# Modulated transformer layer with windowed grouped attention and top-2 routed experts

A Trainium2 kernel in raw Bass, and a series of changes to it. Each change is traced through the code, then its result is given.

The kernel runs a software pipeline of slots that PE, ACT, Vector and Pool each walk in their own program, beside a program of the sync queue, and these programs are ordered against each other only by semaphores. In each slot PE fills one of two ring banks per entry of `RING` (normalized inputs, keys, values, queries, router work), ACT, Vector and Pool empty and rotate them, and ACT and Vector split operands into a high and a low float16 part. Slots 0 to 63 also start one attention unit each, which goes through scores, softmax, transposed probabilities, attention and output projection. Slots below 0 prepare the attention weights, begin the modulation gates and fill the opening entries, and several buffers such as `stage` serve more than one purpose in turn. Tokens are then scattered to expert regions, 40 row blocks go through the experts, and the two weighted results are added back.

## The inputs

The reference program's inputs, by name, type and shape:

~~~text
L0_attn_x: float32 [2, 1024, 256]
L0_attn_Wq: float32 [256, 2048]
L0_attn_bq: float32 [2048]
L0_attn_Wk: float32 [256, 512]
L0_attn_bk: float32 [512]
L0_attn_Wv: float32 [256, 512]
L0_attn_bv: float32 [512]
L0_attn_Wo: float32 [2048, 256]
L0_attn_bo: float32 [256]
L0_ffn_w_gate: float32 [256, 8]
L0_ffn_w1: float32 [8, 256, 512]
L0_ffn_w3: float32 [8, 256, 512]
L0_ffn_w2: float32 [8, 512, 256]
L0_c: float32 [2, 256]
L0_wmod: float32 [256, 1536]
~~~

## The kernel

This version passes the check below. Parts that the changes do not touch are left out, as marked.

~~~python
import math
from contextlib import ExitStack
import numpy as np
import concourse.bass as bass
from concourse import mybir
from concourse.alu_op_type import AluOpType as ALU
B, S, E = 2, 1024, 256
NQ, NKV, HD = 16, 4, 128
HG = NQ // NKV
WINDOW = 64
NX, TOPK, INNER = 8, 2, 512
SOFTCAP, EPS = 30.0, 1e-5
P = 128
EC = E // P
TILES = S // P
ALL = B * TILES
TOKENS = B * S
HALF = TILES // 2
W_SCALE = 64.0
P_SCALE = 64.0
K_SCALE = 1.0 / math.sqrt(HD)
MASKED = -1e30
REGION = TOKENS + P
ROWS = NX * REGION + P
UNUSED_ROW = NX * REGION
SLOTS = 40
ROW = 2 * E + 2
SKIP = TOPK * TOKENS
HALVES = ALL // HALF
PER_HALF = NKV * HALF
UNITS = HALVES * PER_HALF
FIRST_SLOT, LAST_SLOT = -11, (HALVES - 1) * PER_HALF + 33
Q_AHEAD = 6
def ring_entries():
    at = {}
    for i, pair in enumerate([[("ln", 0, 0), ("ln", 0, 1)]]
                             + [[("k", 0, 2 * i), ("k", 0, 2 * i + 1)] for i in range(2)]
                             + [[("v", 0, 2 * i), ("v", 0, 2 * i + 1)] for i in range(2)]
                             + [[("q", 2 * i, 0), ("q", 2 * i + 1, 0)] for i in range(3)]):
        at[i - 9 if i else -10] = pair
    for k in range(UNITS - Q_AHEAD):
        at[k] = [("q", k + Q_AHEAD, 0)]
    for H in range(1, HALVES):
        first = PER_HALF * H
        for kind, slots in (("ln", (-17, -16)), ("v", (-13, -12, -11, -10)), ("k", (-7, -5, -4, -3))):
            for j, d in enumerate(slots):
                at.setdefault(first + d, []).append((kind, H, j))
    for H in range(HALVES):
        for d, e in ((23, ("lt", H, 0)), (24, ("lt", H, 1)), (26, ("lg", H, 0)), (30, ("rk", H, 0))):
            at.setdefault(PER_HALF * H + d, []).append(e)
    return at
RING = ring_entries()
assert max(map(len, RING.values())) <= 2
ORDER = [e for k in sorted(RING) for e in RING[k]]
ENTRIES = len(ORDER)
NTH = {e: n for n, e in enumerate(ORDER)}
VAL_AT = {e: n for n, e in enumerate(e for e in ORDER if e[0] == "v")}
ROPED = [e for e in ORDER if e[0] in "qk"]
SPLIT = [e for e in ORDER if e[0] in ("q", "k", "ln")]
NSPLIT = len(SPLIT)
ON_POOL = [e for k in sorted(RING) for e in RING[k] if e[0] in "qk" and k >= 0 and (e[0] == "k" or len(RING[k]) == 1)]
ON_VECTOR = [e for e in ROPED if e not in ON_POOL]
NZ, NA = 3, 4
NORMS = sorted([(FIRST_SLOT, "in", 0)] + [(PER_HALF * H - (19 if H == 1 else 22), "in", H) for H in range(1, HALVES)]
               + [(PER_HALF * H + 20, "out", H) for H in range(HALVES)])
NORM_AT = {slot: n for n, (slot, _, _) in enumerate(NORMS)}
X_ORDER = [0, 1, 2, 3, 4, 5, 6, 8, 10, 11, 12, 7, 9] + list(range(13, 3 * NX))
SPLIT_X = {59: [0], 60: [1], 61: [2], 62: [3], 63: [4], 64: [5, 6], 65: [7, 8], 66: [9, 10], 68: [11],
           69: [12, 13, 14], 73: [15, 16, 17]}
LATE_X = 18
assert sorted(X_ORDER) == list(range(3 * NX)) and sum(SPLIT_X.values(), []) == list(range(LATE_X))
ROPE_IN = 16 * 5
SMALL_IN = 16 * 11
POOL_READY = 7
def layer_kernel(nc, x, wq, bq, wk, bk, wv, bv, wo, bo, w_gate, w1, w3, w2, c_t, wmod,
# ... lines 76 to 78 left out
    ACT = mybir.ActivationFunctionType
    X = mybir.AxisListType.X
    routed = nc.dram_tensor("routed", [ROWS, ROW], f16).ap()
    results = nc.dram_tensor("results", [TOPK * TOKENS, E], f32).ap()
    with ExitStack() as ctx:
        def sb(name, shape, dt):
            return ctx.enter_context(nc.sbuf_tensor(name, shape, dt))
        def sem(name):
            return ctx.enter_context(nc.semaphore(name))
        PER_X = 6 * 1024
        region = sb("region", [P, NX * PER_X], f16)
        taken = [0]
        def carve(cols):
            at = taken[0]
            taken[0] += cols
            assert taken[0] <= NX * PER_X
            return region[:, at:at + cols]
# ... lines 96 to 99 left out
        KEYS = WINDOW + S
# ... lines 101 to 146 left out
        G = [P, HALF, NX]
# ... lines 148 to 170 left out
        NST = 8
        def xst(n):
            return (stage, xstage, arot_stage, q_stage)[n % NST // 2][:, n % 2, :]
# ... lines 174 to 188 left out
        PAIRS = ALL // 2
        pair = region[:, 0:PAIRS * TOPK * 2 * E * 2].bitcast(f32).rearrange(
            "p (a k t n) -> p a k t n", a=PAIRS, k=TOPK, t=2)
        def bank(name):
            return ctx.enter_context(nc.psum_tensor(name, [P, 512], f32))
# ... lines 194 to 296 left out
        def slot_list():
            return range(FIRST_SLOT, LAST_SLOT + 1)
        def norm_in(H):
            return xn if H == 0 else stage[:, 0, :].rearrange("p (t n) -> p t n", t=HALF)
        def tail_at(k, d):
            return next((H for H in range(HALVES) if k == PER_HALF * H + d), None)
        SPLIT_AT = {e: n for n, e in enumerate(SPLIT)}
        ROPED_AT = {e: n for n, e in enumerate(ROPED)}
        def rotated(e):
            return (s_rotated_pool, ON_POOL.index(e) + 1) if e in ON_POOL else (s_rotated, ON_VECTOR.index(e) + 1)
        def bias_of(e):
            kind, i, j = e
            return (i % PER_HALF) // HALF * HG + i % HG if kind == "q" else NQ + j
        def dest(e, s):
            kind, i, j = e
            src = arot[:, SPLIT_AT[e] % NA, :]
            if kind == "q":
                return (q_s[:, i // 4 % 2, s, :, i % 4, :], src.rearrange("p (t q) -> p t q", q=64))
            if kind == "k":
                return keys[:, j, s, WINDOW + 512 * (i % 2):WINDOW + 512 * (i % 2 + 1)], src
            return hT[:, s, j, 512 * (i % 2):512 * (i % 2 + 1)], src
        @block.sync
        def _(sp):
# ... lines 320 to 322 left out
            wmod_v = wmod.rearrange("(c p) n -> p c n", p=P)
            sp.dma_start(wmod_s[:, :, 0:512], wmod_v[:, :, 0:512]).then_inc(s_cols_in, 16)
            sp.dma_start(ident_f[:, :], ident).then_inc(s_ident_in, 16)
            sp.dma_start(wk_f, wk.rearrange("(c p) n -> p c n", p=P)).then_inc(s_wkv_in[0], 16)
# ... lines 327 to 330 left out
            sp.dma_start(wq_f, wq.rearrange("(c p) n -> p c n", p=P)).then_inc(s_wq_in, 16)
            sp.dma_start(wmod_s[:, :, 512:1536], wmod_v[:, :, 512:1536]).then_inc(s_wmod_in, 16)
            for dst, src in ((masks[:, :, :].bitcast(u16), mask_t), (ident_h[:, :], ident16),
                             (ident_b[:, :].bitcast(u16), identb),
# ... lines 335 to 343 left out
            for i in range(4):
                if i >= 2:
                    sp.wait_ge(s_wo_lo, i - 1)
                sp.dma_start(stage[:, i % 2, :].rearrange("p (h n) -> p h n", h=4),
                             wo[4 * i * HD:4 * (i + 1) * HD, :].rearrange("(h p) n -> p h n", p=P)
# ... lines 349 to 377 left out
            for e in range(NX):
                row = nc.sync.value_load(counts_i[0:1, e:e + 1], min_val=0, max_val=ROWS - P)
                sp.dma_start(routed[bass.ds(row, P), :], pad[:, :]).then_inc(s_pads_written, 16)
            sp.wait_ge(s_routed_rows, HALVES * TOPK * HALF * 16)
            sp.wait_ge(s_pads_written, 16 * (NX + 1))
            sp.wait_ge(s_slots_ready, 1)
            sp.wait_ge(s_expert_lo, 3 * NX - 2)
            def load_slot(i, a, first):
                row = nc.sync.value_load(slot_ri[0:1, bass.ds(i * 4 + a, 1)] if not isinstance(i, int)
                                         else slot_ri[0:1, a:a + 1], min_val=0, max_val=ROWS - P)
                if not first:
                    sp.wait_ge(s_y_written[a % 2], (i * 2 + a // 2 - 1) * 16)
                sp.dma_start(x_rows[:, a, :], routed[bass.ds(row, P), :]).then_inc(s_slot_in[a], 16)
            for a in range(4):
                load_slot(0, a, True)
            with sp.Fori(1, SLOTS // 4) as i:
                for a in range(4):
                    load_slot(i, a, False)
            for a in range(2):
                sp.wait_ge(s_y_written[a], SLOTS // 2 * 16)
            res_v = results.rearrange("(k t p) n -> p k t n", k=TOPK, p=P)
            out_v = out.rearrange("(t p) n -> p t n", p=P)
            for n in range(PAIRS):
                for k in range(TOPK):
                    sp.dma_start(pair[:, n, k, :, :], res_v[:, k, 2 * n:2 * n + 2, :]).then_inc(s_pair_in[n], 16)
            for n in range(PAIRS):
                sp.wait_ge(s_summed_up, n + 1)
# ... lines 405 to 407 left out
        def _(pe):
            mm = nc.tensor.matmul
            def three(out_ap, lhs, rhs, first, last):
                mm(out_ap, lhs(0), rhs(0), start=first, stop=False)
                mm(out_ap, lhs(0), rhs(1), start=False, stop=False)
                return mm(out_ap, lhs(1), rhs(0), start=False, stop=last)
            pe.wait_ge(s_cols_in, 16)
            pe.wait_ge(s_silu_done, 1)
            for v in range(4):
                for c in range(EC):
                    last = mm(score[0][:, B * v:B * (v + 1)], wmod_s[:, c, v * P:(v + 1) * P], silu_c[:, c, :],
                              start=(c == 0), stop=(c == EC - 1))
            last.then_inc(s_mod_cols, 1)
            def modulation():
                pe.wait_ge(s_wmod_in, 16)
                pe.wait_ge(s_wide_done, 1)
                for bb in range(B):
                    for half in range(2):
                        for c in range(EC):
                            last = mm((t_ps, o_ps, y_ps[0], y_ps[1])[2 * bb + half][:, :], wide_c[:, c, bb, :],
                                      wmod_s[:, c, 512 * (half + 1):512 * (half + 2)],
                                      start=(c == 0), stop=(c == EC - 1))
                        last.then_inc(s_mod_wide, 1)
            def entry(e):
                kind, i, j = e
                n = NTH[e]
                bank = ring[n % 2]
                if n >= 2:
                    pe.wait_ge(s_ring_freed, n - 1)
                if kind == "ln":
                    if i == 0:
                        pe.wait_ge(s_ident_in, 16)
                    pe.wait_ge(s_normed, i + 1)
                    for t in range(HALF):
                        last = nc.tensor.transpose(bank[:, t * P:(t + 1) * P], norm_in(i)[:, t, j * P:(j + 1) * P],
                                                   ident_f[:, :])
                elif kind in "kq":
                    half = i if kind == "k" else i // PER_HALF
                    cols = slice(half % 2 * 512, (half % 2 + 1) * 512)
                    if kind == "k":
                        w, at = wk_s, j * HD
                        if e == ("k", 0, 0):
                            pe.wait_ge(s_wkv_lo, 1)
                    else:
                        w, at = wq_s, bias_of(e) * HD
                        if i == 0:
                            pe.wait_ge(s_wq_lo, 2 * EC)
                    pe.wait_ge(s_split_lo, SPLIT_AT[("ln", half, 1)] + 1)
                    for c in range(EC):
                        last = three(bank[:, :], lambda s: w[:, s, c, at:at + HD],
                                     lambda s: hT[:, s, c, cols], c == 0, c == EC - 1)
                elif kind == "v":
                    at = (i % 2 * HALF + j) * P
                    rows = slice(at, at + P)
                    if e == ("v", 0, 0):
                        pe.wait_ge(s_wkv_lo, 2)
                    pe.wait_ge(s_split_lo, SPLIT_AT[("ln", i, 1)] + 1)
                    for c in range(EC):
                        last = three(bank[:, :], lambda s: hT[:, s, c, rows], lambda s: wv_s[:, s, c, :],
                                     c == 0, c == EC - 1)
                elif kind == "lt":
                    pe.wait_ge(s_h2_done, i + 1)
                    for t in range(2):
                        for c in range(EC):
                            last = nc.tensor.transpose(bank[:, (2 * t + c) * P:(2 * t + c + 1) * P],
                                                       xn[:, 2 * j + t, c * P:(c + 1) * P], ident_f[:, :])
                elif kind == "lg":
                    pe.wait_ge(s_ring_freed, NTH[("lt", i, 1)] + 1)
                    for t in range(HALF):
                        for c in range(EC):
                            at = (2 * (t % 2) + c) * P
                            last = mm(bank[:, t * NX:(t + 1) * NX], h2T[:, t // 2, at:at + P], wg_s[:, c, :],
                                      start=(c == 0), stop=(c == EC - 1))
                else:
                    pe.wait_ge(s_shifted_s, i + 1)
                    width = (HALF + 1) * NX
                    mm(bank[:, 0:width], lower_h[:, :], chosen[:, :, :].rearrange("p t n -> p (t n)"),
                       start=True, stop=False)
                    for t in range(HALF):
                        m = HALF - t
                        last = mm(bank[:, (t + 1) * NX:width].rearrange("p (t n) -> p t n", n=NX), ones_h[:, :],
                                  chosen[:, t:t + 1, :].to_broadcast([P, m, NX]), start=False, stop=(m == 1))
                last.then_inc(s_ring_filled, 1)
            def where(k):
                h = k // PER_HALF
                return h, k // HALF % NKV, HALF * (h % 2) + k % HALF
            def scores(k):
                h, g, t = where(k)
                if k >= 2:
                    pe.wait_ge(s_exped, k - 1)
                if k == 0:
                    pe.wait_ge(s_small_in, SMALL_IN)
                    pe.wait_ge(s_pool_ready, POOL_READY)
                if k % 4 == 0:
                    need = max(SPLIT_AT[("q", k + 3, 0)], SPLIT_AT[("k", h, g)])
                    pe.wait_ge(s_split_lo, need + 1)
                bank = score[k % 2]
                mm(bank[:, :], ident_b[:, :], masks[:, 1 if t == 0 else 0, :], start=True, stop=False)
                for blk in range(2):
                    for hp in range(2):
                        cols = bank[:, (2 * blk + hp) * P:(2 * blk + hp + 1) * P]
                        def kk(s):
                            if blk:
                                at = WINDOW + t * P
                                return keys[:, g, s, at:at + P]
                            v = keys[:, g, s, 0:P]
                            return bass.AP(v.tensor, v.offset + WINDOW + t * P,
                                           [list(v.ap[0]), [-WINDOW, 2], [1, WINDOW]])
                        def qq(s):
                            return q_s[:, k // 4 % 2, s, 2 * (t % HALF) + blk, 2 * hp:2 * hp + 2, :].rearrange(
                                "p h q -> p (h q)")
                        mm(cols, qq(0), kk(0), start=False, stop=False)
                        mm(cols, qq(0), kk(1), start=False, stop=False)
                        last = mm(cols, qq(1), kk(0), start=False, stop=(blk == 1 and hp == 1))
                last.then_inc(s_scored, 1)
            def transposed(k):
                pe.wait_ge(s_normalized, k + 1)
                if k == 0:
                    pe.wait_ge(s_wide_taken, 4)
                if k >= 1:
                    pe.wait_ge(s_pT_lo, k)
                for j in range(4):
                    last = nc.tensor.transpose(t_ps[:, j * P:(j + 1) * P], probs[:, k % 2, j, :], ident_f[:, :])
                last.then_inc(s_probs_t, 1)
            def attend(k):
# ... lines 533 to 536 left out
                if k % PER_HALF == 0:
                    pe.wait_ge(s_vals_crossed[h % 2], (h // 2 + 1) * 64)
                o_v = o_ps[:, :].rearrange("p (h n) -> p h n", h=HG)
                for blk in range(2):
                    v = vals_of[blk]
# ... lines 542 to 546 left out
            def project(k):
                h, g, t = where(k)
                u = k % 4
                pe.wait_ge(s_att_lo, k + 1)
                if h >= 1 and g == 0 and u % 2 == 0:
                    pe.wait_ge(s_y_taken, 2 * h - 1 + u // 2)
                if k == 0:
                    pe.wait_ge(s_wo_lo, 4)
                cols = y_ps[u // 2][:, (u % 2) * E:(u % 2 + 1) * E]
                for n in range(HG):
                    for i, (sa, sw) in enumerate(((0, 0), (0, 1), (1, 0))):
                        last = mm(cols, att[:, k % 2, sa, n, :], wo_s[:, sw, g * HG + n, :],
                                  start=(g == 0 and n == 0 and i == 0 and u % 2 == 0),
                                  stop=(g == 3 and n == 3 and i == 2), skip_group_check=True)
                last.then_inc(s_projected, 1)
            for k in slot_list():
                if k == -5:
                    modulation()
                if 0 <= k < UNITS:
                    scores(k)
                for e in RING.get(k, ()):
                    entry(e)
                if 0 <= k - 1 < UNITS:
                    transposed(k - 1)
                if 0 <= k - 2 < UNITS:
                    attend(k - 2)
                if 0 <= k - 3 < UNITS:
                    project(k - 3)
            pe.wait_ge(s_expert_lo, 3 * NX)
            pe.wait_ge(s_slots_ready, 1)
            x_ps, it_ps, d_ps = ring[0], t_ps, o_ps
            x_ps_h = x_ps[:, :].bitcast(f16)
            def rows_t(s, i, a, first):
                pe.wait_ge(s_slot_in[a], (i + 1) * 16)
                if not first:
# ... lines 582 to 586 left out
            def up(s, a, early):
                e = nc.tensor.value_load(slot_xi[0:1, bass.ds(s, 1)] if not isinstance(s, int)
                                         else slot_xi[0:1, s:s + 1], min_val=0, max_val=NX - 1)
                pe.wait_ge(s_xT_done, s + 1)
                if not early:
                    pe.wait_ge(s_inner_done, s - 1)
                for w, (bank, done) in enumerate(((score[a % 2], s_up_ps), (y_ps[a % 2], s_gate_ps))):
                    for c in range(EC):
                        last = three(bank[:, :], lambda q: xT[:, a % 2, (2 * q + c) * P:(2 * q + c + 1) * P],
# ... lines 596 to 606 left out
            def down(s, a, first):
# ... lines 608 to 616 left out
                last.then_inc(s_down_ps, 1)
            def slot(i, a, head):
                s = i * 4 + a
                rows_t(s, i, a, head and a == 0)
                if not head or a >= 2:
                    down(s - 2, a - 2, head and a == 2)
                if not head or a >= 1:
                    inner_t(s - 1, a - 1, head and a == 1)
                up(s, a, head and a < 2)
# ... lines 626 to 634 left out
        def _(act):
            A = nc.scalar.activation
            act.wait_ge(s_c_in, 16)
            A(silu_c[:, :, :], c_s[:, :, :], ACT.Silu).then_inc(s_silu_done, 1)
            def split_wkv(i):
                act.wait_ge(s_wkv_in[i], 16)
                A((wk_s, wv_s)[i][:, 0], (wk_f, wv_f)[i], ACT.Copy, scale=(W_SCALE * K_SCALE, W_SCALE)[i]
                  ).then_inc(s_wkv_hi, 1)
            def split_wq(c):
                if c == 0:
                    act.wait_ge(s_wq_in, 16)
                for n in range(2):
                    A(wq_s[:, 0, c, n * 1024:(n + 1) * 1024], wq_f[:, c, n * 1024:(n + 1) * 1024],
                      ACT.Copy, scale=W_SCALE).then_inc(s_wq_hi, 1)
            def split_wo(i):
                act.wait_ge(s_wo_in[i % 2], 16 * (i // 2 + 1))
                A(wo_s[:, 0, 4 * i:4 * (i + 1), :], stage[:, i % 2, :].rearrange("p (h n) -> p h n", h=4),
                  ACT.Copy, scale=W_SCALE).then_inc(s_wo_hi, 1)
            split_wkv(0)
            split_wkv(1)
            act.wait_ge(s_scaled_bias, 1)
            def split_expert(n):
# ... lines 657 to 666 left out
                at = m // 3 * PER_X + m % 3 * 2048
                A(region[:, at:at + 1024], xst(n), ACT.Copy, scale=W_SCALE).then_inc(s_expert_hi, 1)
            def swap(e):
                r, n = ROPED_AT[e], NTH[e]
# ... lines 671 to 679 left out
            for k in slot_list():
                if 0 <= k - 2 < UNITS:
                    u = k - 2
                    act.wait_ge(s_probs_t, u + 1)
                    if u >= 2:
                        act.wait_ge(s_att_ps, u - 1)
                    A(pT[:, u % 2, 0, :], t_ps[:, :], ACT.Copy, scale=P_SCALE).then_inc(s_pT_hi, 1)
                if 0 <= k - 3 < UNITS:
                    u = k - 3
# ... lines 689 to 694 left out
                if 0 <= k < UNITS:
# ... lines 696 to 701 left out
                    last.then_inc(s_exped, 1)
                for e in RING.get(k, ()):
                    if e[0] in "qk":
                        swap(e)
                    elif e[0] == "v":
                        act.wait_ge(s_ring_filled, NTH[e] + 1)
                        if e[1] >= 2:
                            act.wait_ge(s_att_ps, PER_HALF * (e[1] - 1))
                            if e[1] % 2 == 0 and e[2] == 3:
                                act.wait_ge(s_att_ps, PER_HALF * (e[1] - 1) + 1)
                        A(vals[:, 0, e[1] % 2 * HALF + e[2], :], ring[NTH[e] % 2][:, :], ACT.Copy,
                          scale=1 / W_SCALE).then_inc(s_val_hi, 1)
                for e in RING.get(k - 1, ()):
                    if e in SPLIT_AT:
                        if e[0] == "ln":
                            act.wait_ge(s_ring_freed, NTH[e] + 1)
                        else:
                            turned_sum, value = rotated(e)
                            act.wait_ge(turned_sum, value)
                        if e[0] == "q" and e[1] >= 8:
                            act.wait_ge(s_scored, e[1] // 4 * 4 - 4)
                        if e[0] == "k" and e[1] >= 2:
                            last_use = (PER_HALF * (e[1] - 1) + HALF * e[2] if e[1] % 2 == 0
                                        else PER_HALF * (e[1] - 2) + HALF * e[2] + 3)
                            act.wait_ge(s_scored, last_use + 1)
                        dst, src = dest(e, 0)
                        A(dst, src, ACT.Copy).then_inc(s_split_hi, 1)
                if k in (-9, -8):
                    split_wq(k + 9)
                if -7 <= k < -3:
                    split_wo(k + 7)
                if k == -4:
                    for bb in range(B):
                        for v in range(2):
                            act.wait_ge(s_mod_wide, 2 * bb + v + 1)
                            A(gates[:, 2 * v:2 * v + 2, bb, :],
                              (t_ps, o_ps, y_ps[0], y_ps[1])[2 * bb + v][:, :].rearrange("p (v n) -> p v n", v=2),
                              ACT.Copy).then_inc(s_wide_taken, 1)
                h = tail_at(k, 23)
                if h is not None:
                    act.wait_ge(s_h2_done, h + 1)
                    if h:
                        act.wait_ge(s_routed_rows, h * 128)
                    A(pay[:, :, 0:E], xn[:, :, :], ACT.Copy).then_inc(s_pay_hi, 1)
                h = tail_at(k, 27)
                if h is not None:
                    act.wait_ge(s_ring_freed, NTH[("lg", h, 0)] + 1)
                    A(capped[:, :, :], logit[:, :, :], ACT.Tanh, scale=1 / SOFTCAP).then_inc(s_capped_s, 1)
                h = tail_at(k, 30)
                if h is not None:
# ... lines 752 to 755 left out
            for n in range(LATE_X, 3 * NX):
                split_expert(n)
            def inner_hi(s, a, early):
                act.wait_ge(s_innerT_ps, s + 1)
                if not early:
                    act.wait_ge(s_down_ps, s - 1)
                A(innerT[:, a % 2, 0, :], t_ps[:, :], ACT.Copy).then_inc(s_innerT_hi, 1)
            def result(s, half, a, early):
                act.wait_ge(s_down_ps, s + 1)
                if not early:
                    act.wait_ge(s_y_written[a % 2], half * 16)
                A(y_s[:, a % 2, :], o_ps[:, 0:E], ACT.Copy, scale=1 / W_SCALE).then_inc(s_y_out, 1)
            def slot(i, a, head):
                s = i * 4 + a
                if not head or a >= 1:
                    inner_hi(s - 1, a - 1, head and a < 3)
                if not head or a >= 2:
                    result(s - 2, i * 2 + a // 2 - 1, a - 2, head)
                act.wait_ge(s_up_ps, s + 1)
                if not head or a >= 2:
                    act.wait_ge(s_inner_done, s - 1)
                A(silu_g[:, a % 2, :], score[a % 2][:, :], ACT.Silu, scale=1 / W_SCALE
                  ).then_inc(s_silu_g_done, 1)
            for a in range(4):
                slot(0, a, True)
            with act.Fori(1, SLOTS // 4) as i:
                for a in range(4):
                    slot(i, a, False)
            result(SLOTS - 2, SLOTS // 2 - 1, 0, False)
            inner_hi(SLOTS - 1, 1, False)
            result(SLOTS - 1, SLOTS // 2 - 1, 1, False)
            for n in range(PAIRS):
                act.wait_ge(s_pair_in[n], 32)
                for t in range(2):
                    last = A(pair[:, n, 0, t, :], pair[:, n, 0, t, :], ACT.Copy,
                             scale=weight[:, 0, 2 * n + t:2 * n + t + 1])
                last.then_inc(s_first_done, 1)
        @block.vector
        def _(dve):
            V = nc.vector
            done = [0]
            def link(ins):
                done[0] += 1
                ins.then_inc(s_vector_step, 1)
                dve.wait_ge(s_vector_step, done[0])
            S_ = V.scalar_tensor_tensor
            dve.wait_ge(s_silu_done, 1)
            for c in range(EC):
                last = V.tensor_copy(wide_c[:, c], silu_c[:, c, :].unsqueeze(2).to_broadcast([P, B, P]))
            last.then_inc(s_wide_done, 1)
            def modulation_and_biases():
                dve.wait_ge(s_mod_cols, 1)
# ... lines 808 to 816 left out
            def split_wk():
                dve.wait_ge(s_wkv_hi, 1)
                S_(wk_s[:, 1], wk_f, W_SCALE * K_SCALE, wk_s[:, 0], ALU.mult, ALU.subtract).then_inc(s_wkv_lo, 1)
            def split_wv():
                dve.wait_ge(s_wkv_hi, 2)
                S_(wv_s[:, 1], wv_f, W_SCALE, wv_s[:, 0], ALU.mult, ALU.subtract).then_inc(s_wkv_lo, 1)
            def split_wq(c):
                for n in range(2):
                    dve.wait_ge(s_wq_hi, 2 * c + n + 1)
                    S_(wq_s[:, 1, c, n * 1024:(n + 1) * 1024], wq_f[:, c, n * 1024:(n + 1) * 1024], W_SCALE,
                       wq_s[:, 0, c, n * 1024:(n + 1) * 1024], ALU.mult, ALU.subtract).then_inc(s_wq_lo, 1)
            def split_wo(i):
                dve.wait_ge(s_wo_hi, i + 1)
                S_(wo_s[:, 1, 4 * i:4 * (i + 1), :], stage[:, i % 2, :].rearrange("p (h n) -> p h n", h=4), W_SCALE,
                   wo_s[:, 0, 4 * i:4 * (i + 1), :], ALU.mult, ALU.subtract).then_inc(s_wo_lo, 1)
            def form_gates(i):
                gv = gates_flat[:, (0, 3)[i // 4 % 2], :]
# ... lines 834 to 849 left out
            def split_expert(n):
                dve.wait_ge(s_expert_hi, n + 1)
                at = X_ORDER[n] // 3 * PER_X + X_ORDER[n] % 3 * 2048
                S_(region[:, at + 1024:at + 2048], xst(n), W_SCALE, region[:, at:at + 1024],
                   ALU.mult, ALU.subtract).then_inc(s_expert_lo, 1)
            def xt(t, n=1):
                return x_flat[:, t * E:(t + n) * E]
            def statistics(n):
                _, which, H = NORMS[n]
                if which == "in":
                    dve.wait_ge(s_x_in[H], 16)
                else:
                    dve.wait_ge(s_y_done, 2 * H + 2)
                for i in range(HALF):
                    last = V.bn_stats(stats[:, i, :], xt(HALF * H + i))
                link(last)
                for i in range(HALF):
                    last = V.bn_aggr(mean_var[:, i, :], stats[:, i, :])
                link(last)
                V.tensor_scalar(var_eps[:, :], mean_var[:, :, 1], EPS, None, ALU.add).then_inc(s_variance, 1)
            def normalize(n):
                _, which, H = NORMS[n]
                dve.wait_ge(s_rstd_done, n + 1)
                if which == "in":
                    for i in range(HALF):
                        last = V.tensor_scalar(norm_in(H)[:, i, :], xt(HALF * H + i), mean_var[:, i, 0:1],
                                               rstd[:, i:i + 1], ALU.subtract, ALU.mult)
                    last.then_inc(s_normed, 1)
                else:
                    for i in range(HALF):
                        last = S_(xn[:, i, :], xt(HALF * H + i), mean_var[:, i, 0:1], gates[:, 2, H // 2, :],
                                  ALU.subtract, ALU.mult)
                    last.then_inc(s_scaled, 1)
            def modulate(H):
                dve.wait_ge(s_scaled, H + 1)
                for i in range(HALF):
                    last = S_(xn[:, i, :], xn[:, i, :], rstd[:, i:i + 1], gates[:, 1, H // 2, :], ALU.mult, ALU.add)
                last.then_inc(s_h2_done, 1)
            def take(e):
                kind, i, j = e
                n = NTH[e]
                bank = ring[n % 2]
                if e in SPLIT_AT and SPLIT_AT[e] >= NA:
                    dve.wait_ge(s_split_lo, SPLIT_AT[e] - NA + 1)
                if kind in "kq":
                    col = bias_of(e)
                    half = (i if kind == "k" else i // PER_HALF) % 2
                    dve.wait_ge(s_swapped, ROPED_AT[e] + 1)
                    last = S_(arot[:, SPLIT_AT[e] % NA, :], bank[:, :], bias_c[:, col:col + 1],
                              cos_s[:, half * 512:(half + 1) * 512], ALU.add, ALU.mult)
                elif kind == "v":
                    dve.wait_ge(s_val_hi, VAL_AT[e] + 1)
# ... lines 902 to 920 left out
            def rotate(e):
                r, a = ROPED_AT[e], arot[:, SPLIT_AT[e] % NA, :]
                dve.wait_ge(s_turned, r + 1)
                dve.wait_ge(s_ring_freed, NTH[e] + 1)
                V.tensor_tensor(a, a, zrot[:, r % NZ, :], ALU.add).then_inc(s_rotated, 1)
            def low(e):
                dve.wait_ge(s_split_hi, SPLIT_AT[e] + 1)
                (hi, src), (lo, _) = dest(e, 0), dest(e, 1)
                V.tensor_tensor(lo, src, hi, ALU.subtract).then_inc(s_split_lo, 1)
            def residual(h, q):
                dve.wait_ge(s_projected, PER_HALF * h + 12 + 2 * q + 2)
                dve.wait_ge(s_residual, HALF * h + 2 * q + 2)
                ga2 = gates[:, 0, h // 2, :].unsqueeze(1).to_broadcast([P, 2, E])
# ... lines 934 to 948 left out
            def gate_choice(h):
                dve.wait_ge(s_capped_s, h + 1)
                pick(one1, capped[:, :, :])
                V.tensor_tensor(shifted[:, :, :], capped[:, :, :], best[:, :].unsqueeze(2).to_broadcast(G),
                                ALU.subtract)
                link(S_(tmp[:, :, :], one1[:, :, :], -4.0, capped[:, :, :], ALU.mult, ALU.add))
            def second_choice(h):
                pick(one2, tmp[:, :, :])
                V.tensor_tensor(chosen[:, 0:HALF, :], one1[:, :, :], one2[:, :, :], ALU.add
                                ).then_inc(s_shifted_s, 1)
# ... lines 959 to 977 left out
            def row_max(k):
                if 0 <= k < UNITS:
                    dve.wait_ge(s_scored, k + 1)
                    V.tensor_reduce(neg_max[:, k % 2, :], score[k % 2][:, :].rearrange("p (j n) -> p j n", j=4),
                                    X, ALU.max, negate=True).then_inc(s_maxed, 1)
            for k in slot_list():
# ... lines 984 to 991 left out
                if 0 <= k - 2 < UNITS:
                    u = k - 2
                    dve.wait_ge(s_pT_hi, u + 1)
                    S_(pT[:, u % 2, 1, :], t_ps[:, :], P_SCALE, pT[:, u % 2, 0, :], ALU.mult, ALU.subtract
                       ).then_inc(s_pT_lo, 1)
                if not hurry:
                    row_max(k)
                if 0 <= k - 3 < UNITS:
                    u = k - 3
                    g = u // HALF % NKV
                    dve.wait_ge(s_att_hi, u + 1)
                    S_(att[:, u % 2, 1].rearrange("p h n -> p (h n)"), o_ps[:, :],
                       bias_c[:, NQ + NKV + g:NQ + NKV + g + 1],
                       att[:, u % 2, 0].rearrange("p h n -> p (h n)"), ALU.add, ALU.subtract
                       ).then_inc(s_att_lo, 1)
                if not hurry:
                    for e in RING.get(k - 1, ()):
                        take(e)
                if 0 <= k < UNITS:
                    dve.wait_ge(s_exped, k + 1)
                    V.reciprocal(inv_sum[:, k % 2, :], row_sum[:, k % 2, :]).then_inc(s_summed, 1)
                for e in RING.get(k - 1, ()):
                    if e in ON_VECTOR:
                        rotate(e)
                for e in RING.get(k - 2, ()):
                    if e in SPLIT_AT:
                        low(e)
                if k == -9:
                    split_wv()
                if k in (-8, -7):
                    split_wq(k + 8)
                if -6 <= k < -2:
                    split_wo(k + 6)
                if k == FIRST_SLOT:
                    statistics(0)
                    normalize(0)
                elif k in NORM_AT:
                    statistics(NORM_AT[k])
                elif k - 1 in NORM_AT and k - 1 != FIRST_SLOT:
                    normalize(NORM_AT[k - 1])
                if -2 <= k < 3:
                    if k == -2:
                        dve.wait_ge(s_wide_taken, 4)
                        dve.wait_ge(s_small_in, SMALL_IN)
                    form_gates(2 * k + 4)
# ... lines 1037 to 1067 left out
            SG = [P, SLOTS, NX]
# ... lines 1069 to 1086 left out
            def inner_lo(s, a):
                dve.wait_ge(s_innerT_hi, s + 1)
                V.tensor_tensor(innerT[:, a % 2, 1, :], t_ps[:, :], innerT[:, a % 2, 0, :], ALU.subtract
                                ).then_inc(s_innerT_lo, 1)
            def slot(i, a, head):
                s = i * 4 + a
                dve.wait_ge(s_xT_ps, s + 1)
                if not head or a >= 2:
                    dve.wait_ge(s_gate_ps, s - 1)
                V.tensor_copy(xT[:, a % 2, :], x_ps_h[:, 0:512]).then_inc(s_xT_done, 1)
                if not head or a >= 1:
                    inner_lo(s - 1, a - 1)
                dve.wait_ge(s_silu_g_done, s + 1)
                dve.wait_ge(s_gate_ps, s + 1)
                if not head or a >= 2:
                    dve.wait_ge(s_innerT_ps, s - 1)
                S_(inner[:, a % 2, :], y_ps[a % 2][:, :], 1 / W_SCALE, silu_g[:, a % 2, :], ALU.mult, ALU.mult
                   ).then_inc(s_inner_done, 1)
# ... lines 1105 to 1120 left out
        def _(pool):
            Q = nc.gpsimd
# ... lines 1123 to 1129 left out
            def rsqrt(n):
                pool.wait_ge(s_variance, n + 1)
                Q.tensor_tensor(rstd[:, :], var_eps[:, :], power[:, :], ALU.pow).then_inc(s_rstd_done, 1)
# ... lines 1133 to 1139 left out
            def route(h, c, rows, tiles):
                pool.wait_ge(s_place_set, 2 * h + c + 1)
                for i in tiles:
                    Q.indirect_dma_start(
                        routed, bass.IndirectOffsetOnAxis(ap=rows_i[:, c, i:i + 1].bitcast(u32), axis=0),
                        rows[:, i, :], None).then_inc(s_routed_rows, 16)
            for k in slot_list():
                for e in RING.get(k - 1, ()):
                    if e in ON_POOL:
                        a, r = arot[:, SPLIT_AT[e] % NA, :], ROPED_AT[e]
                        pool.wait_ge(s_turned, r + 1)
                        pool.wait_ge(s_ring_freed, NTH[e] + 1)
                        Q.tensor_tensor(a, a, zrot[:, r % NZ, :], ALU.add).then_inc(s_rotated_pool, 1)
                if 0 <= k < UNITS:
                    pool.wait_ge(s_summed, k + 1)
                    if k >= 2:
                        pool.wait_ge(s_probs_t, k - 1)
                    Q.tensor_tensor(probs[:, k % 2], exps[:, k % 2],
                                    inv_sum[:, k % 2, :].unsqueeze(2).to_broadcast([P, 4, P]), ALU.mult
                                    ).then_inc(s_normalized, 1)
                for e in RING.get(k, ()):
                    if e in ROPED_AT:
                        r = ROPED_AT[e]
                        half = (e[1] if e[0] == "k" else e[1] // PER_HALF) % 2
                        z = zrot[:, r % NZ, :]
                        pool.wait_ge(s_swapped, r + 1)
                        Q.tensor_tensor(z, z, sin_s[:, half * 512:(half + 1) * 512], ALU.mult
                                        ).then_inc(s_turned, 1)
                if k == -6:
                    pool.wait_ge(s_wq_lo, 2 * EC)
                    Q.memset(valx[:, :, 0, :], 0.0).then_inc(s_pool_ready, 1)
                if k in NORM_AT:
                    rsqrt(NORM_AT[k])
                if 4 <= k % (2 * PER_HALF) < 4 + TILES and 0 <= k < UNITS:
                    b = k // (2 * PER_HALF)
                    t = b * TILES + k % (2 * PER_HALF) - 4
                    if t == b * TILES:
                        pool.wait_ge(s_gates_ready, 1)
                        pool.wait_ge(s_normed, 2 * b + 2)
                    Q.tensor_tensor(x_s[:, t, :], x_s[:, t, :], ga_bo[:, b, :], ALU.add).then_inc(s_residual, 1)
                if k == PER_HALF * (HALVES - 1) + 26:
                    pool.wait_ge(s_pay_lo, HALVES)
                    Q.tensor_copy(pay_again[:, :, 0:2 * E], pay[:, :, 0:2 * E])
                for d, c, tiles in ((32, 0, (0, 1)), (33, 0, (2, 3)), (35, 1, (0, 1)), (36, 1, (2, 3))):
                    if (h := tail_at(k, d)) is not None and h < HALVES - 1:
                        if tiles[0] == 0:
                            set_places(h, c, pay)
                        route(h, c, pay, tiles)
                if k == PER_HALF * (HALVES - 1) + 32:
                    set_places(HALVES - 1, 0, pay)
                    set_places(HALVES - 1, 1, pay_again)
                    route(HALVES - 1, 0, pay, range(HALF))
                    route(HALVES - 1, 1, pay_again, range(HALF))
            def scatter(s, a):
                pool.wait_ge(s_y_out, s + 1)
# ... lines 1195 to 1200 left out
            for n in range(PAIRS):
                pool.wait_ge(s_mixed, n + 1)
                x2 = x_s[:, 2 * n:2 * n + 2, :]
                Q.tensor_tensor(x2, x2, pair[:, n, 0], ALU.add).then_inc(s_summed_up, 1)
def _pairs_last(a, heads):
    n = a.shape[-1]
    return a.reshape(a.shape[:-1] + (heads, HD // 2, 2)).swapaxes(-1, -2).reshape(a.shape[:-1] + (n,))
def _constants():
# ... lines 1209 to 1219 left out
    tile = lambda e, o: np.tile(np.hstack([e, e, o, o]), (2, 1))
# ... lines 1221 to 1229 left out
def kernel(**inputs):
# ... lines 1231 to 1245 left out
    for name, v in given.items():
        v = np.ascontiguousarray(v)
        arrays[f"in_{name}"] = v
        args[name] = nc.dram_tensor(f"in_{name}", v.shape, _mybir.dt.from_np(v.dtype), kind="ExternalInput").ap()
    out = nc.dram_tensor("out", (TOKENS, E), _mybir.dt.float32, kind="ExternalOutput").ap()
# ... lines 1251 to 1254 left out
~~~

## The check

Each version is built for the chip and then run in the instruction-level simulator with its race detector on. The run must end, and the outputs must be finite and agree with the reference within bounds. A version can fail by a data race (a PSUM bank conflict among them), a semaphore race, a deadlock, NaN or inf, wrong values, a read of memory that it has not written, or a refusal by the build. The simulator fills memory that was never written with NaN and refuses most reads of bytes that still belong to an earlier tile.

## Change 1, to the kernel above

~~~diff
--- before.py
+++ after.py
@@ -29,17 +29,18 @@
 HALVES = ALL // HALF
 PER_HALF = NKV * HALF
 UNITS = HALVES * PER_HALF
-FIRST_SLOT, LAST_SLOT = -11, (HALVES - 1) * PER_HALF + 33
+FIRST_SLOT, LAST_SLOT = -9, (HALVES - 1) * PER_HALF + 33
 Q_AHEAD = 6
 def ring_entries():
     at = {}
-    for i, pair in enumerate([[("ln", 0, 0), ("ln", 0, 1)]]
-                             + [[("k", 0, 2 * i), ("k", 0, 2 * i + 1)] for i in range(2)]
-                             + [[("v", 0, 2 * i), ("v", 0, 2 * i + 1)] for i in range(2)]
-                             + [[("q", 2 * i, 0), ("q", 2 * i + 1, 0)] for i in range(3)]):
-        at[i - 9 if i else -10] = pair
+    for i, pair in enumerate([[("ln", 0, 0), ("ln", 0, 1)], [], [("k", 0, 0), ("v", 0, 0)],
+                              [("v", 0, 1), ("v", 0, 2)], [("v", 0, 3), ("q", 0, 0)], [("q", 1, 0), ("q", 2, 0)],
+                              [("q", 3, 0), ("q", 4, 0)], [("q", 5, 0)]]):
+        at[FIRST_SLOT + 1 + i] = pair
     for k in range(UNITS - Q_AHEAD):
         at[k] = [("q", k + Q_AHEAD, 0)]
+    for j, k in enumerate((1, 2, 7)):
+        at[k].append(("k", 0, j + 1))
     for H in range(1, HALVES):
         first = PER_HALF * H
         for kind, slots in (("ln", (-17, -16)), ("v", (-13, -12, -11, -10)), ("k", (-7, -5, -4, -3))):
@@ -58,7 +59,7 @@
 ROPED = [e for e in ORDER if e[0] in "qk"]
 SPLIT = [e for e in ORDER if e[0] in ("q", "k", "ln")]
 NSPLIT = len(SPLIT)
-ON_POOL = [e for k in sorted(RING) for e in RING[k] if e[0] in "qk" and k >= 0 and (e[0] == "k" or len(RING[k]) == 1)]
+ON_POOL = [e for k in sorted(RING) for e in RING[k] if e[0] in "qk" and (k >= 0 or e[1] % 2 == 0) and (k < 0 or e[0] == "k" or len(RING[k]) == 1)]
 ON_VECTOR = [e for e in ROPED if e not in ON_POOL]
 NZ, NA = 3, 4
 NORMS = sorted([(FIRST_SLOT, "in", 0)] + [(PER_HALF * H - (19 if H == 1 else 22), "in", H) for H in range(1, HALVES)]
@@ -418,16 +419,14 @@
                     last = mm(score[0][:, B * v:B * (v + 1)], wmod_s[:, c, v * P:(v + 1) * P], silu_c[:, c, :],
                               start=(c == 0), stop=(c == EC - 1))
             last.then_inc(s_mod_cols, 1)
-            def modulation():
-                pe.wait_ge(s_wmod_in, 16)
-                pe.wait_ge(s_wide_done, 1)
-                for bb in range(B):
-                    for half in range(2):
-                        for c in range(EC):
-                            last = mm((t_ps, o_ps, y_ps[0], y_ps[1])[2 * bb + half][:, :], wide_c[:, c, bb, :],
-                                      wmod_s[:, c, 512 * (half + 1):512 * (half + 2)],
-                                      start=(c == 0), stop=(c == EC - 1))
-                        last.then_inc(s_mod_wide, 1)
+            def modulation(i):
+                if i == 0:
+                    pe.wait_ge(s_wmod_in, 16)
+                    pe.wait_ge(s_wide_done, 1)
+                for c in range(EC):
+                    last = mm((t_ps, o_ps, y_ps[0], y_ps[1])[i][:, :], wide_c[:, c, i // 2, :],
+                              wmod_s[:, c, 512 * (i % 2 + 1):512 * (i % 2 + 2)], start=(c == 0), stop=(c == EC - 1))
+                last.then_inc(s_mod_wide, 1)
             def entry(e):
                 kind, i, j = e
                 n = NTH[e]
@@ -560,12 +559,12 @@
                                   stop=(g == 3 and n == 3 and i == 2), skip_group_check=True)
                 last.then_inc(s_projected, 1)
             for k in slot_list():
-                if k == -5:
-                    modulation()
                 if 0 <= k < UNITS:
                     scores(k)
                 for e in RING.get(k, ()):
                     entry(e)
+                if -6 <= k < -2:
+                    modulation(k + 6)
                 if 0 <= k - 1 < UNITS:
                     transposed(k - 1)
                 if 0 <= k - 2 < UNITS:
@@ -718,6 +717,8 @@
                         else:
                             turned_sum, value = rotated(e)
                             act.wait_ge(turned_sum, value)
+                        if e == ("q", 0, 0):
+                            act.wait_ge(s_mod_wide, 4)
                         if e[0] == "q" and e[1] >= 8:
                             act.wait_ge(s_scored, e[1] // 4 * 4 - 4)
                         if e[0] == "k" and e[1] >= 2:
@@ -726,17 +727,16 @@
                             act.wait_ge(s_scored, last_use + 1)
                         dst, src = dest(e, 0)
                         A(dst, src, ACT.Copy).then_inc(s_split_hi, 1)
-                if k in (-9, -8):
-                    split_wq(k + 9)
-                if -7 <= k < -3:
-                    split_wo(k + 7)
-                if k == -4:
-                    for bb in range(B):
-                        for v in range(2):
-                            act.wait_ge(s_mod_wide, 2 * bb + v + 1)
-                            A(gates[:, 2 * v:2 * v + 2, bb, :],
-                              (t_ps, o_ps, y_ps[0], y_ps[1])[2 * bb + v][:, :].rearrange("p (v n) -> p v n", v=2),
-                              ACT.Copy).then_inc(s_wide_taken, 1)
+                if k in (-7, -6):
+                    split_wq(k + 7)
+                if -5 <= k < -1:
+                    split_wo(k + 5)
+                if -6 <= k < -2:
+                    bb, v = divmod(k + 6, 2)
+                    act.wait_ge(s_mod_wide, k + 7)
+                    A(gates[:, 2 * v:2 * v + 2, bb, :],
+                      (t_ps, o_ps, y_ps[0], y_ps[1])[k + 6][:, :].rearrange("p (v n) -> p v n", v=2),
+                      ACT.Copy).then_inc(s_wide_taken, 1)
                 h = tail_at(k, 23)
                 if h is not None:
                     act.wait_ge(s_h2_done, h + 1)
@@ -1016,12 +1016,12 @@
                 for e in RING.get(k - 2, ()):
                     if e in SPLIT_AT:
                         low(e)
-                if k == -9:
+                if k == -7:
                     split_wv()
-                if k in (-8, -7):
-                    split_wq(k + 8)
-                if -6 <= k < -2:
-                    split_wo(k + 6)
+                if k in (-6, -5):
+                    split_wq(k + 6)
+                if -4 <= k < 0:
+                    split_wo(k + 4)
                 if k == FIRST_SLOT:
                     statistics(0)
                     normalize(0)
@@ -1165,7 +1165,7 @@
                         pool.wait_ge(s_swapped, r + 1)
                         Q.tensor_tensor(z, z, sin_s[:, half * 512:(half + 1) * 512], ALU.mult
                                         ).then_inc(s_turned, 1)
-                if k == -6:
+                if k == -4:
                     pool.wait_ge(s_wq_lo, 2 * EC)
                     Q.memset(valx[:, :, 0, :], 0.0).then_inc(s_pool_ready, 1)
                 if k in NORM_AT:
~~~

The change starts the schedule at -9, moves three first-half key entries to later slots, spreads modulation over slots -6 to -3, and makes ACT wait on `s_mod_wide` before splitting the first query. Two things are to be checked: whether PE can bring `s_mod_wide` to 4 without work ACT does after that wait, and whether `split_wo(2)` has read `stage` before `normalize` for half 1 writes it.

PE calls `modulation(k + 6)` after a slot's entries, so group 3 follows queries 1 and 2 in slot -3. Query 2 is ring entry 9 and waits for `s_ring_freed` 8, which covers query 0, entry 7. Vector's `take` of query 0 waits for `s_swapped` 2, from ACT's swap in slot -4. ACT's wait for 4 stands in slot -3, below its swaps, so PE needs nothing behind it and the count arrives.

Vector runs `split_wo(0)` to `split_wo(3)` in slots -4 to -1. Half 1 has its statistics in slot 16 - 19 = -3 and `normalize` in slot -2. There `split_wo(2)` is issued first and reads `stage[:, 0, :]`, the buffer of `norm_in(1)`, which `normalize` then writes. Its one wait, `dve.wait_ge(s_rstd_done, n + 1)`, leads through Pool to the `s_variance` increment of slot -3, older than that read. The Trainium skill ("VectorE: DVE Perf Modes") calls the drain between Vector instructions a start-to-start gap and not a data-visibility fence. The write to `stage` is unordered against the read: a data race.

Verdict: it fails with a data race.

Result: the version failed with a data race.

~~~text
RaceCondition: Single-core race (core 0)
WRITE(stage) without proper synchronization with prior op READ(stage) which is DVE instruction #53, but this WRITE is only synchronized with DVE instructions through #49.
Prior Instruction I-7043 : DVE TensorScalarPtr wait:S[wo_hi]>=3 out=[dt.float16@region_set+18432:[[49152, 128], [1, 1024]]] in=[dt.float32@stage_set:[[2048, 128], [1, 1024]], 64, dt.float16@region_set+14336:[[49152, 128], [1, 1024]]] op0=AluOpType.mult reverse0=False op1=AluOpType.subtract reverse1=False apply_transpose=False is_tensor_scalar_addr=False is_scalar_tensor_tensor=True is_tensor_tensor_scan=False negate_second_output=False  update:S[wo_lo]++1
[cut]
~~~

## Change 2, to the kernel above

~~~diff
--- before.py
+++ after.py
@@ -726,17 +726,16 @@
                             act.wait_ge(s_scored, last_use + 1)
                         dst, src = dest(e, 0)
                         A(dst, src, ACT.Copy).then_inc(s_split_hi, 1)
-                if k in (-9, -8):
-                    split_wq(k + 9)
+                if k in (-8, -7):
+                    split_wq(k + 8)
+                if -6 <= k < -2:
+                    split_wo(k + 6)
                 if -7 <= k < -3:
-                    split_wo(k + 7)
-                if k == -4:
-                    for bb in range(B):
-                        for v in range(2):
-                            act.wait_ge(s_mod_wide, 2 * bb + v + 1)
-                            A(gates[:, 2 * v:2 * v + 2, bb, :],
-                              (t_ps, o_ps, y_ps[0], y_ps[1])[2 * bb + v][:, :].rearrange("p (v n) -> p v n", v=2),
-                              ACT.Copy).then_inc(s_wide_taken, 1)
+                    bb, v = divmod(k + 7, 2)
+                    act.wait_ge(s_mod_wide, k + 8)
+                    A(gates[:, 2 * v:2 * v + 2, bb, :],
+                      (t_ps, o_ps, y_ps[0], y_ps[1])[k + 7][:, :].rearrange("p (v n) -> p v n", v=2),
+                      ACT.Copy).then_inc(s_wide_taken, 1)
                 h = tail_at(k, 23)
                 if h is not None:
                     act.wait_ge(s_h2_done, h + 1)
@@ -781,9 +780,11 @@
             with act.Fori(1, SLOTS // 4) as i:
                 for a in range(4):
                     slot(i, a, False)
-            result(SLOTS - 2, SLOTS // 2 - 1, 0, False)
-            inner_hi(SLOTS - 1, 1, False)
-            result(SLOTS - 1, SLOTS // 2 - 1, 1, False)
+            for a in range(SLOTS % 4):
+                slot(SLOTS // 4, a, False)
+            result(SLOTS - 2, (SLOTS - 2) // 2, SLOTS - 2, False)
+            inner_hi(SLOTS - 1, SLOTS - 1, False)
+            result(SLOTS - 1, (SLOTS - 1) // 2, SLOTS - 1, False)
             for n in range(PAIRS):
                 act.wait_ge(s_pair_in[n], 32)
                 for t in range(2):
@@ -871,6 +872,8 @@
                 _, which, H = NORMS[n]
                 dve.wait_ge(s_rstd_done, n + 1)
                 if which == "in":
+                    if H == 1:
+                        dve.wait_ge(s_wo_lo, 3)
                     for i in range(HALF):
                         last = V.tensor_scalar(norm_in(H)[:, i, :], xt(HALF * H + i), mean_var[:, i, 0:1],
                                                rstd[:, i:i + 1], ALU.subtract, ALU.mult)
@@ -1016,12 +1019,12 @@
                 for e in RING.get(k - 2, ()):
                     if e in SPLIT_AT:
                         low(e)
-                if k == -9:
+                if k == -8:
                     split_wv()
-                if k in (-8, -7):
-                    split_wq(k + 8)
-                if -6 <= k < -2:
-                    split_wo(k + 6)
+                if k in (-7, -6):
+                    split_wq(k + 7)
+                if -5 <= k < -1:
+                    split_wo(k + 5)
                 if k == FIRST_SLOT:
                     statistics(0)
                     normalize(0)
~~~

The change spreads ACT's gate copies over slots -7 to -4, moves several weight splits one slot later, rewrites the final expert calls, and adds a `s_wo_lo` wait to `normalize`. Two things are to be checked: whether PE reaches `modulation` at slot -5 without work ACT does after its slot -7 wait on `s_mod_wide`, and whether `s_wo_lo` reaches 3 independently of that `normalize`.

ACT's slot -7 swaps keys 2 and 3, splits keys 0 and 1, runs `split_wq(1)`, and only then waits for `s_mod_wide` 1. PE's last entry before `modulation` in slot -5 is `("v", 0, 1)`, ring entry 7, which waits for `s_ring_freed` 6 and so for key 3. Vector's `take` of key 3, in slot -6, waits for `s_swapped` 4, raised above ACT's wait, and for `s_split_lo` 2, supplied by the two `ln` entries. Vector's slot -7 needs `s_wq_hi` 2, from ACT's slot -8. PE then issues all four groups in a row, so the waits for 1 to 4 are met.

Vector's `split_wo(2)` is issued in slot -3 and makes the third `s_wo_lo` increment; `normalize` for half 1 comes in slot -2. That split needs `s_wo_hi` 3 from ACT's slot -4, and load 2 needs `s_wo_lo` 1. None of these needs `normalize`.

In the final calls `SLOTS % 4` is 0, so the loop is empty, both halves are 19, and 38 and 39 modulo 2 are 0 and 1: the arguments act as before.

Verdict: it passes the check.

Result: the version passed the check.

## Change 3, on top of change 2

~~~diff
--- before.py
+++ after.py
@@ -29,7 +29,7 @@
 HALVES = ALL // HALF
 PER_HALF = NKV * HALF
 UNITS = HALVES * PER_HALF
-FIRST_SLOT, LAST_SLOT = -11, (HALVES - 1) * PER_HALF + 33
+FIRST_SLOT, LAST_SLOT = -10, (HALVES - 1) * PER_HALF + 33
 Q_AHEAD = 6
 def ring_entries():
     at = {}
@@ -418,16 +418,14 @@
                     last = mm(score[0][:, B * v:B * (v + 1)], wmod_s[:, c, v * P:(v + 1) * P], silu_c[:, c, :],
                               start=(c == 0), stop=(c == EC - 1))
             last.then_inc(s_mod_cols, 1)
-            def modulation():
-                pe.wait_ge(s_wmod_in, 16)
-                pe.wait_ge(s_wide_done, 1)
-                for bb in range(B):
-                    for half in range(2):
-                        for c in range(EC):
-                            last = mm((t_ps, o_ps, y_ps[0], y_ps[1])[2 * bb + half][:, :], wide_c[:, c, bb, :],
-                                      wmod_s[:, c, 512 * (half + 1):512 * (half + 2)],
-                                      start=(c == 0), stop=(c == EC - 1))
-                        last.then_inc(s_mod_wide, 1)
+            def modulation(i):
+                if i == 0:
+                    pe.wait_ge(s_wmod_in, 16)
+                    pe.wait_ge(s_wide_done, 1)
+                for c in range(EC):
+                    last = mm((t_ps, o_ps, y_ps[0], y_ps[1])[i][:, :], wide_c[:, c, i // 2, :],
+                              wmod_s[:, c, 512 * (i % 2 + 1):512 * (i % 2 + 2)], start=(c == 0), stop=(c == EC - 1))
+                last.then_inc(s_mod_wide, 1)
             def entry(e):
                 kind, i, j = e
                 n = NTH[e]
@@ -560,12 +558,12 @@
                                   stop=(g == 3 and n == 3 and i == 2), skip_group_check=True)
                 last.then_inc(s_projected, 1)
             for k in slot_list():
-                if k == -5:
-                    modulation()
                 if 0 <= k < UNITS:
                     scores(k)
                 for e in RING.get(k, ()):
                     entry(e)
+                if -7 <= k < -3:
+                    modulation(k + 7)
                 if 0 <= k - 1 < UNITS:
                     transposed(k - 1)
                 if 0 <= k - 2 < UNITS:
@@ -718,6 +716,8 @@
                         else:
                             turned_sum, value = rotated(e)
                             act.wait_ge(turned_sum, value)
+                        if e == ("q", 0, 0):
+                            act.wait_ge(s_mod_wide, 4)
                         if e[0] == "q" and e[1] >= 8:
                             act.wait_ge(s_scored, e[1] // 4 * 4 - 4)
                         if e[0] == "k" and e[1] >= 2:
@@ -780,11 +780,9 @@
             with act.Fori(1, SLOTS // 4) as i:
                 for a in range(4):
                     slot(i, a, False)
-            for a in range(SLOTS % 4):
-                slot(SLOTS // 4, a, False)
-            result(SLOTS - 2, (SLOTS - 2) // 2, SLOTS - 2, False)
-            inner_hi(SLOTS - 1, SLOTS - 1, False)
-            result(SLOTS - 1, (SLOTS - 1) // 2, SLOTS - 1, False)
+            result(SLOTS - 2, SLOTS // 2 - 1, 0, False)
+            inner_hi(SLOTS - 1, 1, False)
+            result(SLOTS - 1, SLOTS // 2 - 1, 1, False)
             for n in range(PAIRS):
                 act.wait_ge(s_pair_in[n], 32)
                 for t in range(2):
@@ -1168,7 +1166,7 @@
                         pool.wait_ge(s_swapped, r + 1)
                         Q.tensor_tensor(z, z, sin_s[:, half * 512:(half + 1) * 512], ALU.mult
                                         ).then_inc(s_turned, 1)
-                if k == -6:
+                if k == -5:
                     pool.wait_ge(s_wq_lo, 2 * EC)
                     Q.memset(valx[:, :, 0, :], 0.0).then_inc(s_pool_ready, 1)
                 if k in NORM_AT:
~~~

The change starts the schedule at -10, issues modulation one matmul group per slot from -7, adds an ACT wait on `s_mod_wide` before the first query split, and restores the final expert calls. Two things are to be checked: whether `s_normed` is raised without waiting on the `ln` entries now in the first slot, and whether each `s_mod_wide` wait on ACT can be met by PE.

The `ln` entries stand in slot -10, now `FIRST_SLOT`, and PE's `pe.wait_ge(s_normed, i + 1)` holds PE alone. In that slot Vector has no older entry to take; `statistics(0)` waits for `s_x_in[0]` and `normalize(0)` for `s_rstd_done` 1. Pool's `rsqrt(0)` runs in its own slot -10 on `s_variance` 1. Nothing in this chain waits for PE's `ln` entries, so `s_normed` rises.

PE issues groups 0 to 3 in slots -7 to -4, behind ring entries 5, 7, 9 and 11. Those wait for `s_ring_freed` 4, 6, 8 and 10: key 1, key 3, value 1, value 3. Vector's `take` of these waits for ACT's swap or value copy of slots -8, -7, -6 and -5, each ahead of any gate copy in its slot, while ACT's waits for 1 to 4 stand in slots -7 to -4. Query 0 also needs `s_wq_lo` 4, fed by `split_wq(1)` above ACT's wait in slot -7. Vector's slot -5, which comes before its `take` of value 3, also runs `split_wo(0)`, whose `s_wo_hi` 1 ACT raises in slot -6 above its wait for 2. The added wait for 4 stands in slot -3, after slot -4 has already met 4.

The final expert calls keep half 19 and parities 0 and 1.

Verdict: it passes the check.

Result: the version passed the check.

## Change 4, on top of change 2

~~~diff
--- before.py
+++ after.py
@@ -872,8 +872,6 @@
                 _, which, H = NORMS[n]
                 dve.wait_ge(s_rstd_done, n + 1)
                 if which == "in":
-                    if H == 1:
-                        dve.wait_ge(s_wo_lo, 3)
                     for i in range(HALF):
                         last = V.tensor_scalar(norm_in(H)[:, i, :], xt(HALF * H + i), mean_var[:, i, 0:1],
                                                rstd[:, i:i + 1], ALU.subtract, ALU.mult)
@@ -1019,12 +1017,12 @@
                 for e in RING.get(k - 2, ()):
                     if e in SPLIT_AT:
                         low(e)
-                if k == -8:
+                if k == -9:
                     split_wv()
-                if k in (-7, -6):
-                    split_wq(k + 7)
-                if -5 <= k < -1:
-                    split_wo(k + 5)
+                if k in (-8, -7):
+                    split_wq(k + 8)
+                if -6 <= k < -2:
+                    split_wo(k + 6)
                 if k == FIRST_SLOT:
                     statistics(0)
                     normalize(0)
~~~

The change moves Vector's `split_wv`, `split_wq` and `split_wo` one slot earlier and removes the `s_wo_lo` wait from `normalize`. Two things are to be checked: whether each Vector wait on `s_wq_hi` and `s_wo_hi` can be met while ACT waits on `s_mod_wide`, and whether all reads of `stage` by `split_wo(2)` are over before `normalize` for half 1 writes it.

Vector's `split_wq(0)` and `split_wq(1)` now stand in slots -8 and -7 and need `s_wq_hi` 2 and 4. ACT raises these in its slots -8 and -7, above the first `s_mod_wide` wait. Vector's `split_wo(0)` in slot -6 needs `s_wo_hi` 1, which ACT raises in slot -6, behind that first wait. PE meets the wait in slot -5 after ring entries 6 and 7, which need `s_ring_freed` 5 and 6: keys 2 and 3. Vector takes both in slot -6 ahead of `split_wo(0)`, on swaps ACT made in slot -7 above its wait. PE issues all four groups together, so ACT's later waits are met and `s_wo_hi` goes on to 4.

ACT's read of `stage[:, 0, :]` in `split_wo(2)` ends before Vector's, through `s_wo_hi` 3. Vector's own read is in slot -4. `statistics` for half 1 follows in slot -3 on a queue that the Trainium skill ("PSUM — Partial Sum Buffer") states is strict FIFO; its `s_variance` 2 releases Pool's `rsqrt`, and `s_rstd_done` 2 releases `normalize` in slot -2. Both reads are over before the write.

Verdict: it passes the check.

Result: the version passed the check.
